# A change to a kernel

A Trainium2 kernel in Tile for eight cores. Each change is traced through the code before it is run; then its result is given, and at the end why.

## The inputs

From the reference program:

~~~python
kernel_name = 'mk_audio_tower_d1_tok_audfeat512_r4_853c15'
~~~

The reference program's inputs, by name, type and shape, before any split over the cores:

~~~text
x: bfloat16 [8, 64, 1000]
L0_tok_W1: bfloat16 [202, 808]
L0_tok_b1: bfloat16 [808]
L0_tok_W2: bfloat16 [808, 128]
L0_tok_b2: bfloat16 [128]
L0_attn_A: bfloat16 [32, 32]
L0_attn_B: bfloat16 [32, 128]
L0_attn_C: bfloat16 [128, 32]
L0_attn_D: bfloat16 [128]
L0_attn_log_dt: bfloat16 [128]
L0_attn_W_out: bfloat16 [128, 128]
L0_attn_b_out: bfloat16 [128]
L0_ffn_Wuz: bfloat16 [256, 128]
L0_ffn_buz: bfloat16 [256]
L0_ffn_Wwz: bfloat16 [256, 256]
L0_ffn_bwz: bfloat16 [256]
L0_ffn_Wur: bfloat16 [256, 128]
L0_ffn_bur: bfloat16 [256]
L0_ffn_Wwr: bfloat16 [256, 256]
L0_ffn_bwr: bfloat16 [256]
L0_ffn_Wu: bfloat16 [256, 128]
L0_ffn_bu: bfloat16 [256]
L0_ffn_Ww: bfloat16 [256, 256]
L0_ffn_bw: bfloat16 [256]
L0_ffn_Wo: bfloat16 [128, 256]
L0_ffn_bo: bfloat16 [128]
~~~

## The kernel

This version passes the check below. Lines that stand in the diff are not repeated here, as marked.

~~~python
import numpy as np
import ml_dtypes
import concourse.bass as bass
import concourse.tile as tile
from concourse import mybir
DT = mybir.dt
AF = mybir.ActivationFunctionType
OP = mybir.AluOpType
ET = mybir.EngineType
F32, F16, BF = DT.float32, DT.float16, DT.bfloat16
L = 320
CHUNKS = [(0, 16), (16, 32), (32, 64), (64, 128), (128, 192), (192, 256), (256, 320)]
NDBL = 19
PI = float(np.pi)
def input_shard_spec():
    return {"x": (("core_a", "core_b", "hbm"), None, None)}
def _dft_table():
    n = np.arange(200)[:, None].astype(np.float64)
    k = np.arange(101)[None, :].astype(np.float64)
    ph = 2 * np.pi * ((n * k) % 200) / 200
    c, s = np.cos(ph), -np.sin(ph)
    s[:, 0] = 0.0
    s[:, 100] = 0.0
    out = np.zeros((128, 2, 2, 2, 101), ml_dtypes.bfloat16)
    for i, m in enumerate((c, s)):
        hi = m.astype(ml_dtypes.bfloat16)
        lo = (m - hi.astype(np.float64)).astype(ml_dtypes.bfloat16)
        for j, w in enumerate((hi, lo)):
            out[:, 0, j, i] = w[:128]
            out[:72, 1, j, i] = w[128:]
    ident = np.eye(128, dtype=ml_dtypes.bfloat16)
    return np.concatenate([ident, out.reshape(128, -1)], axis=1)
def kernel(tc, ins, outs):
    nc = tc.nc
    from contextlib import ExitStack
    with ExitStack() as es:
        sb = es.enter_context(tc.sbuf_pool(name="sb", bufs=1))
        def T(shape, dt, name):
            return sb.tile(shape, dt, name=name)
        mm = nc.tensor.matmul
        V, A_, G = nc.vector, nc.scalar, nc.gpsimd
        table = nc.inline_tensor(_dft_table(), name="dfttab")
        tab = T([128, 128 + 808], BF, "tab")
        x_sb = T([128, 3, 256], BF, "x_sb")
        xr = ins["x"][:, :, :].flatten().rearrange("(t p) -> t p", p=200)
        ld = T([128, 128], BF, "ld")
        a_bf = T([32, 32], BF, "a_bf")
        b_bf = T([32, 128], BF, "b_bf")
        c_bf = T([128, 32], BF, "c_bf")
        d_bf = T([128, 1], BF, "d_bf")
        w1a = T([102, 808], BF, "w1a")
        w1b = T([101, 808], BF, "w1b")
        w2 = T([101, 8, 128], BF, "w2")
        b2bc = T([128, 128], BF, "b2bc")
        bobc = T([128, 128], BF, "bobc")
        wout = T([128, 128], BF, "wout")
        wn = {k: T([128, 2, 256], BF, "wn" + k) for k in "rzc"}
        un = {k: T([128, 2, 128], BF, "un" + k) for k in "rzc"}
        won = T([128, 256], BF, "won")
        biasL = T([128, 3, 256], BF, "biasL")
        boP = T([128, 128], BF, "boP")
        ab16, an16 = T([102, L], F16, "ab16"), T([101, L], F16, "an16")
        ones = T([128, 128], BF, "ones")
        nhalf = T([128, 1], F32, "nhalf")
        tiny = T([128, 1], F32, "tiny")
        G.memset(nhalf[:], -0.5)
        G.memset(tiny[:], 1e-30)
        G.memset(x_sb[:, :, 200:256], 0.0)
        G.memset(x_sb[64:128, 2, 0:200], 0.0)
        G.memset(ab16[96:102, :], 1.0 / 32)
        G.memset(boP[:], 0.0)
        G.memset(biasL[:], 0.0)
        G.memset(ones[:], 1.0)
# ... lines 74 to 82 stand in the diff
        sp.dma_start(out=w1a[0:101, :], in_=ins["L0_tok_W1"][0:101, :])
        sp.dma_start(out=w1a[101:102, :], in_=ins["L0_tok_b1"][:].unsqueeze(0))
        sp.dma_start(out=w2[:], in_=ins["L0_tok_W2"][:, :].rearrange("(c p) d -> p c d", p=101))
        sp.dma_start(out=b2bc[:], in_=ins["L0_tok_b2"][:].partition_broadcast(128))
        sp.dma_start(out=b_bf[:], in_=ins["L0_attn_B"][:, :])
        sp.dma_start(out=wout[:], in_=ins["L0_attn_W_out"][:, :])
        sp.dma_start(out=c_bf[:], in_=ins["L0_attn_C"][:, :])
        sp.dma_start(out=d_bf[:], in_=ins["L0_attn_D"][:].unsqueeze(1))
        sp.dma_start(out=bobc[:], in_=ins["L0_attn_b_out"][:].partition_broadcast(128))
        for k in "rzc":
            sp.dma_start(out=wn[k][:], in_=ins["L0_ffn_Ww" + suf[k]][:, :].rearrange("(h p) d -> p h d", p=128))
            sp.dma_start(out=un[k][:], in_=ins["L0_ffn_Wu" + suf[k]][:, :].rearrange("(h p) d -> p h d", p=128))
        for i, k in enumerate("rzc"):
            sp.dma_start(out=biasL[0:1, i, :], in_=ins["L0_ffn_bu" + suf[k]][:].unsqueeze(0))
            sp.dma_start(out=biasL[1:2, i, :], in_=ins["L0_ffn_bw" + suf[k]][:].unsqueeze(0))
        sp.dma_start(out=won[:], in_=ins["L0_ffn_Wo"][:, :])
        sp.dma_start(out=boP[0:1, :], in_=ins["L0_ffn_bo"][:].unsqueeze(0))
        idb = tab[:, 0:128]
        dft = tab[:, 128:].rearrange("p (k j i f) -> p k j i f", k=2, j=2, i=2)
        id16 = T([128, 128], F16, "id16")
        id32 = T([32, 32], F32, "id32")
        I2 = T([32, 32], F32, "I2")
        pk = es.enter_context(tc.psum_pool(name="pk", bufs=1))
        U = pk.tile([128, 512], F32, name="U")
        X = pk.tile([128, 512], F32, name="X")
        pro = ExitStack()
# ... lines 109 to 117 stand in the diff
        Rm = [T([32, 32], F32, f"Rm{i}") for i in range(3)]
        Pm = [T([32, 32], F32, f"Pm{i}") for i in range(2)]
        AbT, BbT = T([128, 128], F16, "AbT"), T([128, 128], F16, "BbT")
        b32 = T([32, 128], F32, "b32")
        qR, qP = pR[:32, 0:32], pP[:32, 0:32]
# ... lines 123 to 175 stand in the diff
        h = T([128, 3, 128], F32, "h")
        hb2 = T([128, 3, 128], F32, "hb2")
        x1 = T([128, 3, 128], F16, "x1")
        x1T = T([128, 384], F16, "x1T")
        nj = (128, 128, 64)
        def layernorm(dst, src, nm, eng=None):
            n = src.shape[0]
            p0 = src.base_partition() if callable(src.base_partition) else src.base_partition
            st = T([128, 6], F32, "st" + nm)
            ag = T([128, 2], F32, "ag" + nm)
            rs = T([128, 1], F32, "rs" + nm)
            ve = T([128, 1], F32, "ve" + nm)
            sl = slice(p0, p0 + n)
            ops = [
                lambda: V.bn_stats(st[sl, :], src),
                lambda: V.bn_aggr(ag[sl, :], st[sl, :]),
                lambda: V.tensor_scalar(ve[sl, :], ag[sl, 1:2], 1e-5, None, op0=OP.add),
                lambda: G.tensor_tensor(rs[sl, :], ve[sl, :], nhalf[sl, :], op=OP.pow),
                lambda: (eng or V).tensor_scalar(dst, src, ag[sl, 0:1], rs[sl, 0:1], op0=OP.subtract, op1=OP.mult),
            ]
            return ops
        slices = ((0, 128, (0,)), (128, L, (1, 2)))
        f = {}
# ... lines 199 to 313 stand in the diff
        hist = T([128, L + 1, 4], F32, "hist")
        V.memset(hist[:, 0, :], 0.0)
        hv = lambda t: hist[:, t, :].rearrange("p (m i) -> p m i", i=2)[:, :, 1]
        hs16 = T([128, 2, 384], F16, "hs16")
        G.memset(hs16[:], 0.0)
        WS = T([128, 2, 256], F16, "WS")
        two = lambda n, dt: [T([128, 2], dt, n + str(i)) for i in range(2)]
        z, rh = two("z", F32), two("rh", F16)
        four = lambda n: [T([128, 2, 2], F32, n + str(i)) for i in range(2)]
        om, cv = four("om"), four("cv")
        for t in om:
            G.memset(t[:], 0.0)
        flat = lambda x: x[:].rearrange("p m i -> p (m i)")
        c16 = two("c16", F16)
        vp = [T([128, 2, 2], F16, f"vp{i}") for i in range(2)]
        h1 = T([128, 3, 128], F32, "h1")
        x2 = [T([128, 128], F16, f"x2_{i}") for i in range(2)]
        for t in x2:
            G.memset(t[:], 0.0)
        x2T = [T([128, 64], F16, f"x2T_{i}") for i in range(2)]
        o32 = T([128, 128], F32, "o32")
        mine = T([128, 3, 128], BF, "mine")
        G.memset(mine[:], 0.0)
        started = set()
        def wmm(bank, col, w, kh, m, rhs):
            mm(bank[m][:, col:col + 1], w[:, kh, m * 128:(m + 1) * 128], rhs, start=False, stop=True, skip_group_check=True)
        def ssm_mm(k):
            if 0 < k < L:
                mm(U[:, k:k + 1], AbT[:], S[:, k - 1:k], start=False, stop=True, skip_group_check=True)
        def ssm_act(k):
            if k < L:
                A_.activation(S[:, k:k + 1], U[:, k:k + 1], AF.Tanh)
        def bulk(ci, which):
            t0, t1 = CHUNKS[ci]
            for i, k in enumerate("rzc"):
                if k not in which:
                    continue
                for m in range(2):
                    bk = PB[k][m]
                    st = (k, m) not in started
                    started.add((k, m))
                    mm(bk[:, t0:t1], UW[:, i, m * 128:(m + 1) * 128], x2T[ci % 2][:, 0:t1 - t0], start=st, stop=False, skip_group_check=True)
                    mm(bk[:, t0:t1], biasL[:, i, m * 128:(m + 1) * 128], ones[:, 0:t1 - t0], start=False, stop=True, skip_group_check=True)
        def post(ci):
            t0, t1 = CHUNKS[ci]
            j = t0 // 128
            p1 = t1 - j * 128
            p0 = 0 if t1 <= 32 else t0 - j * 128
            sl = slice(p0, p1)
            hh = h1[sl, j, :]
            xx = x2[ci % 2]
            ln = layernorm(xx[sl, :], hh, f"b{ci}", G)
            off = t0 - j * 128
            def a_mm():
                mm(X[:, 0:128], S[:, j * 128:(j + 1) * 128], WCT[:], start=True, stop=True)
            def a_add():
                V.tensor_tensor(hh, X[sl, 0:128], hb2[sl, j, :], op=OP.add)
            def tr():
                mm(X[:, 0:t1 - t0], xx[:], id16[:, off:off + t1 - t0], start=True, stop=True)
            def cp():
                A_.activation(x2T[ci % 2][:, 0:t1 - t0], X[:, 0:t1 - t0], AF.Copy)
            return [
                [("pe", a_mm), ("dve", a_add)],
                [("dve", ln[0])],
                [("dve", ln[1])],
                [("dve", ln[2])],
                [("pool", ln[3]), ("pool", ln[4])],
                [("pe", tr)],
                [("act", cp), ("pe", lambda: bulk(ci, "r"))],
                [("pe0", lambda: bulk(ci, "c")), ("pe", lambda: bulk(ci, "z"))],
            ]
        def outp(t0, t1):
            j = t0 // 128
            sl = slice(t0 - j * 128, t1 - j * 128)
            def cv():
                A_.activation(hs16[:, :, t0:t1], hist[:, t0 + 1:t1 + 1, :].rearrange("p t (m i) -> p m t i", i=2)[:, :, :, 1], AF.Copy)
            def om_():
                for kh in range(2):
                    mm(X[:, 0:128], hs16[:, kh, j * 128:(j + 1) * 128], WoT[:, kh, :], start=(kh == 0), stop=False)
                mm(X[:, 0:128], ones[:], boP[:], start=False, stop=True)
            def sg():
                A_.activation(o32[sl, :], X[sl, 0:128], AF.Sigmoid)
            def ad():
                G.tensor_tensor(mine[sl, j, :], o32[sl, :], h1[sl, j, :], op=OP.add)
            return [[("act", cv)], [("pe", om_)], [("act", sg)], [("pool", ad)]]
        sched = {}
        def place(start, items):
            for i, it in enumerate(items):
                for slot, f in it:
                    sched.setdefault((start + i, slot), []).append(f)
        def run(t, slot):
            for f in sched.get((t, slot), []):
# ... lines 406 to 415 stand in the diff
            CC = ps.tile([128, 2, 512], F32, name="CC")
            ZZ = ps.tile([128, 2, 512], F32, name="ZZ")
            PB = {k: (b[:, 0, :], b[:, 1, :]) for k, b in (("r", RR), ("c", CC), ("z", ZZ))}
            for it in post(0):
                for s in ("act", "pe", "pe0", "dve", "dve0", "pool"):
                    for slot, f in it:
                        if slot == s:
                            f()
            cur = nssm
            ci = 1
            tnow = 0
# ... lines 427 to 432 stand in the diff
                a, b = t % 2, 1 - t % 2
                RP = slice(408 + 2 * a, 410 + 2 * a)
                if t > 0:
                    for kh in range(2):
                        for m in range(2):
                            wmm(PB["r"], t, WS, kh, m, c16[b][:, kh:kh + 1])
                    ssm_act(cur)
                    cur += 1
                    for kh in range(2):
                        V.tensor_tensor(vp[b][:, kh, 1:2], om[b][:, kh, 1:2], c16[b][:, kh:kh + 1], op=OP.mult)
                    V.tensor_tensor_scan(hist[:, t, :], flat(om[b]), flat(cv[b]), 0.0, op0=OP.mult, op1=OP.add)
                    for kh, m in ((0, 1), (1, 0), (1, 1)):
                        wmm(PB["z"], t, W["z"], kh, m, vp[b][:, kh, 0:1])
                    ssm_mm(cur)
                    for kh in range(2):
                        for m in range(2):
                            wmm(PB["z"], t, W["z"], kh, m, vp[b][:, kh, 1:2])
                    A_.activation(RR[:, 0, RP], RR[:, :, t], AF.Sigmoid)
                    ssm_act(cur)
                    cur += 1
                    run(t, "dve0")
                    V.tensor_tensor(rh[a][:], RR[:, 0, RP], hv(t), op=OP.mult)
                A_.activation(om[a][:, 0, 1:2], ZZ[:, 0, t:t + 1], AF.Sigmoid, scale=-1.0)
                A_.activation(z[a][:], ZZ[:, :, t], AF.Sigmoid)
                A_.activation(om[a][:, 1, 1:2], ZZ[:, 1, t:t + 1], AF.Sigmoid, scale=-1.0)
                G.tensor_tensor(vp[a][:, :, 0], z[a][:], hv(t), op=OP.mult)
                G.tensor_tensor(cv[a][:, :, 1], z[a][:], hv(t), op=OP.mult)
                run(t, "pool")
                run(t, "pe0")
                ssm_mm(cur)
                if t > 0:
                    for m in range(2):
                        for kh in range(2):
                            wmm(PB["c"], t, W["c"], kh, m, rh[a][:, kh:kh + 1])
                if t < L - 1:
                    A_.activation(WS[:, 0, 192:256], W["r"][:, 0, 192:256], AF.Copy, scale=om[a][:, 0, 1:2])
                run(t, "act")
                for m in range(2):
                    A_.activation(c16[a][:, m:m + 1], PB["c"][m][:, t:t + 1], AF.Tanh)
                A_.activation(cv[a][:, :, 0], CC[:, :, t], AF.Tanh)
                run(t, "pe")
                if t < L - 1:
                    run(t, "dve")
                    V.tensor_scalar(WS[:, 0, 0:192], W["r"][:, 0, 0:192], om[a][:, 0, 1:2], None, op0=OP.mult)
                    V.tensor_scalar(WS[:, 1, :], W["r"][:, 1, :], om[a][:, 1, 1:2], None, op0=OP.mult)
                    for kh in range(2):
                        for m in range(2):
                            wmm(PB["r"], t + 1, W["r"], kh, m, vp[a][:, kh, 0:1])
                    wmm(PB["z"], t + 1, W["z"], 0, 0, vp[a][:, 0, 0:1])
                else:
                    run(t, "dve")
            a = (L - 1) % 2
            V.tensor_tensor_scan(hist[:, L, :], flat(om[a]), flat(cv[a]), 0.0, op0=OP.mult, op1=OP.add)
            for t in range(L, L + 8):
                for s in ("pe0", "act", "pe", "dve", "dve0", "pool"):
                    run(t, s)
            for it in outp(256, 320):
                for slot, f in it:
                    f()
        every = T([128, 8, 384], BF, "every")
        with tc.collective(replica_groups=[list(range(8))], shared_outs=[every[:]], sems=1) as cc:
            (recv,) = cc.sems
            cc.remote_dma_broadcast_einops(every[:], mine[:].rearrange("p a b -> p (a b)"), remote_sem=recv, repeat="R p f -> S p R f")
            cc.wait_inc(recv, 16, acquire=[every[:]])
        out = outs[0]
        ev = every[:].rearrange("p r (j d) -> p r j d", j=3)
        for j in range(2):
            (nc.sync if j else nc.scalar).dma_start(out=out[:, j * 128:(j + 1) * 128, :].rearrange("r p d -> p r d"), in_=ev[:, :, j, :])
        nc.sync.dma_start(out=out[:, 256:320, :].rearrange("r p d -> p r d"), in_=ev[:64, :, 2, :])
~~~

## The check

Each version is built for the chip and then run in the instruction-level simulator with its race detector on. The run must end, and the outputs must be finite and agree with the reference within bounds. A version can fail by a data race, a semaphore race, a deadlock, NaN or inf, wrong values, a read of memory that it has not written, or a refusal by the build. The simulator fills memory that was never written with NaN and refuses most reads of bytes that still belong to an earlier tile. Tile gives a tile its slot at its first write; tiles of one tag take their slots in the order in which the code first writes them, while other ready work may be reordered; a deadlock over slots is found when the kernel is built.

## Change 1, to the kernel above

~~~diff
--- before.py
+++ after.py
@@ -74,9 +74,10 @@
         suf = {"r": "r", "z": "z", "c": ""}
         sp, ac = nc.sync, nc.scalar
         sp.dma_start(out=ld[:], in_=ins["L0_attn_log_dt"][:].partition_broadcast(128))
-        ac.dma_start(out=tab[:], in_=table[:, :])
+        ac.dma_start(out=tab[:, 0:128], in_=table[:, 0:128])
         sp.dma_start(out=x_sb[:, 0, 0:200], in_=xr[0:128, :])
         sp.dma_start(out=a_bf[:], in_=ins["L0_attn_A"][:, :])
+        sp.dma_start(out=tab[:, 128:], in_=table[:, 128:])
         sp.dma_start(out=x_sb[:, 1, 0:200], in_=xr[128:256, :])
         sp.dma_start(out=x_sb[:64, 2, 0:200], in_=xr[256:320, :])
         sp.dma_start(out=w1b[:], in_=ins["L0_tok_W1"][101:202, :])
@@ -109,9 +110,8 @@
         pp = pro.enter_context(tc.psum_pool(name="pp", bufs=1))
         pR, pP, pRE, pIM, pH0, pH1 = [pp.tile([128, 512], F32, name="q" + n) for n in ("R", "P", "RE", "IM", "H0", "H1")]
         plan = []
-        def at(t, *fns):
-            for fn in fns:
-                plan.append((t, len(plan), fn))
+        def op(eng, dur, fn, r, w, pr, rel=0.0):
+            plan.append((eng, dur, fn, tuple(r.split()), tuple(w.split()), pr, rel))
         e, dts, mh = T([128, 128], F32, "e"), T([128, 1], F32, "dts"), T([128, 2], F32, "mh")
         M, Msq, Mq, MqT, Xm, XT, Zm, invT = [T([32, 32], F32, n) for n in ("M", "Msq", "Mq", "MqT", "Xm", "XT", "Zm", "invT")]
         ss, Dr = T([32, 1], F32, "ss"), T([32, 1], F32, "Dr")
@@ -123,53 +123,61 @@
         AX = mybir.AxisListType.X
         G.memset(AbT[:], 0.0)
         G.memset(BbT[:], 0.0)
-        at(11.1, lambda: A_.activation(e[:], ld[:], AF.Exp),
-           lambda: V.tensor_copy(id32[:], tab[:32, 0:32]),
-           lambda: V.tensor_scalar(e[:], e[:], 1e-4, 1.0, op0=OP.max, op1=OP.min),
-           lambda: V.reduce_sum(dts[:], e[:], axis=AX),
-           lambda: V.tensor_scalar(mh[:, 0:1], dts[:], -0.5 / 128, None, op0=OP.mult),
-           lambda: V.scalar_tensor_tensor(M[:], a_bf[:], mh[:32, 0:1], id32[:], op0=OP.mult, op1=OP.add),
-           lambda: V.tensor_tensor(Msq[:], M[:], M[:], op=OP.mult),
-           lambda: V.reduce_sum(ss[:], Msq[:], axis=AX),
-           lambda: G.tensor_tensor(Dr[:], ss[:], nhalf[:32, :], op=OP.pow))
-        at(13.5, lambda: V.tensor_scalar(mh[:, 1:2], dts[:], 1.0 / 128, None, op0=OP.mult),
-           lambda: V.tensor_scalar(I2[:], id32[:], 2.0, None, op0=OP.mult))
-        at(14.1, lambda: V.tensor_scalar(Mq[:], M[:], Dr[:, 0:1], None, op0=OP.mult),
-           lambda: V.transpose(MqT[:], Mq[:]))
-        TA = 14.7
-        at(TA, lambda: mm(qR, MqT[:], MqT[:], start=True, stop=True),
-           lambda: V.scalar_tensor_tensor(Rm[0][:], qR, -1.0 / 32, id32[:], op0=OP.mult, op1=OP.add),
-           lambda: V.tensor_tensor(Pm[0][:], Rm[0][:], id32[:], op=OP.add))
-        DA = 0.604
+        def vop(dur, fn, r, w, pr=0, rel=0.0):
+            op("DVE", dur, fn, r, w, pr, rel)
+        def pop(dur, fn, r, w, pr=0, rel=0.0):
+            op("PE", dur, fn, r, w, pr, rel)
+        def aop(dur, fn, r, w, pr=0, rel=0.0):
+            op("ACT", dur, fn, r, w, pr, rel)
+        def gop(dur, fn, r, w, pr=0, rel=0.0):
+            op("POOL", dur, fn, r, w, pr, rel)
+        scr = T([128, 2], F32, "scr")
+        aop(0.2, lambda: A_.activation(e[:], ld[:], AF.Exp), "", "e tbl", 0, 11.0)
+        vop(0.085, lambda: V.tensor_copy(id32[:], tab[:32, 0:32]), "", "id32", 0, 11.4)
+        vop(0.135, lambda: V.tensor_scalar(e[:], e[:], 1e-4, 1.0, op0=OP.max, op1=OP.min), "e", "e")
+        vop(0.2, lambda: V.reduce_sum(dts[:], e[:], axis=AX), "e", "dts")
+        vop(0.07, lambda: V.tensor_scalar(mh[:, 0:1], dts[:], -0.5 / 128, None, op0=OP.mult), "dts", "mh0")
+        vop(0.163, lambda: V.scalar_tensor_tensor(M[:], a_bf[:], mh[:32, 0:1], id32[:], op0=OP.mult, op1=OP.add), "mh0 id32", "M")
+        vop(0.1, lambda: V.tensor_tensor(Msq[:], M[:], M[:], op=OP.mult), "M", "Msq")
+        vop(0.1, lambda: V.reduce_sum(ss[:], Msq[:], axis=AX), "Msq", "ss")
+        gop(0.505, lambda: G.tensor_tensor(Dr[:], ss[:], nhalf[:32, :], op=OP.pow), "ss", "Dr")
+        vop(0.07, lambda: V.tensor_scalar(mh[:, 1:2], dts[:], 1.0 / 128, None, op0=OP.mult), "dts", "mh1", 3)
+        vop(0.085, lambda: V.tensor_scalar(I2[:], id32[:], 2.0, None, op0=OP.mult), "id32", "I2", 3)
+        vop(0.146, lambda: V.tensor_scalar(Mq[:], M[:], Dr[:, 0:1], None, op0=OP.mult), "M Dr", "Mq")
+        vop(0.1, lambda: V.transpose(MqT[:], Mq[:]), "Mq", "MqT")
+        pop(0.107, lambda: mm(qR, MqT[:], MqT[:], start=True, stop=True), "MqT", "qR")
+        vop(0.1, lambda: V.scalar_tensor_tensor(Rm[0][:], qR, -1.0 / 32, id32[:], op0=OP.mult, op1=OP.add), "qR id32", "R0")
+        vop(0.1, lambda: V.tensor_tensor(Pm[0][:], Rm[0][:], id32[:], op=OP.add), "R0 id32", "P0")
+        def upd(k):
+            b = (k + 1) % 3
+            pop(0.107, lambda: mm(qP, Rm[b][:], Pm[k % 2][:], start=True, stop=True), f"R{b} P{k % 2}", "qP")
+            vop(0.102, lambda: V.tensor_tensor(Pm[1 - k % 2][:], qP, Pm[k % 2][:], op=OP.add), f"qP P{k % 2}", f"P{1 - k % 2}")
         def dbl(k):
             a, b = k % 3, (k + 1) % 3
-            t = TA + DA * (k + 1)
-            at(t, lambda: mm(qR, Rm[a][:], Rm[a][:], start=True, stop=True))
+            pop(0.107, lambda: mm(qR, Rm[a][:], Rm[a][:], start=True, stop=True), f"R{a}", "qR")
             if k > 0:
-                upd(k - 1, t + 0.01)
-            at(t + 0.29, lambda: V.tensor_copy(Rm[b][:], qR))
-        def upd(k, t):
-            b = (k + 1) % 3
-            at(t, lambda: mm(qP, Rm[b][:], Pm[k % 2][:], start=True, stop=True))
-            at(t + 0.3, lambda: V.tensor_tensor(Pm[1 - k % 2][:], qP, Pm[k % 2][:], op=OP.add))
+                upd(k - 1)
+            vop(0.098, lambda: V.tensor_copy(Rm[b][:], qR), "qR", f"R{b}")
         for k in range(NDBL):
             dbl(k)
-        TE = TA + DA * (NDBL + 1)
-        upd(NDBL - 1, TE)
+        upd(NDBL - 1)
         P = Pm[NDBL % 2]
+        pn = f"P{NDBL % 2}"
         pB = pR[:, 64:96]
-        at(TE + 0.6, lambda: mm(qR, Mq[:], P[:], start=True, stop=True),
-           lambda: mm(qP, P[:], Mq[:], start=True, stop=True),
-           lambda: V.tensor_scalar(Xm[:], qR, 1.0 / 32, None, op0=OP.mult),
-           lambda: V.tensor_scalar(XT[:], qP, 1.0 / 32, None, op0=OP.mult))
-        at(TE + 1.2, lambda: mm(qR, MqT[:], Xm[:], start=True, stop=True),
-           lambda: V.tensor_tensor(Zm[:], I2[:], qR, op=OP.subtract))
-        at(TE + 1.8, lambda: mm(qP, Zm[:], XT[:], start=True, stop=True),
-           lambda: V.tensor_scalar(invT[:], qP, Dr[:, 0:1], None, op0=OP.mult))
-        at(TE + 2.4, lambda: mm(pB, b32[:], invT[:], start=True, stop=True),
-           lambda: V.scalar_tensor_tensor(AbT[:32, 0:32], invT[:], 2.0, id32[:], op0=OP.mult, op1=OP.subtract),
-           lambda: V.tensor_scalar(BbT[:, 0:32], pB, mh[:, 1:2], None, op0=OP.mult))
-        TS = TE + 3.1
+        pop(0.107, lambda: mm(qR, Mq[:], P[:], start=True, stop=True), "Mq " + pn, "qR")
+        pop(0.107, lambda: mm(qP, P[:], Mq[:], start=True, stop=True), "Mq " + pn, "qP")
+        vop(0.098, lambda: V.tensor_scalar(Xm[:], qR, 1.0 / 32, None, op0=OP.mult), "qR", "Xm")
+        vop(0.098, lambda: V.tensor_scalar(XT[:], qP, 1.0 / 32, None, op0=OP.mult), "qP", "XT")
+        pop(0.107, lambda: mm(qR, MqT[:], Xm[:], start=True, stop=True), "MqT Xm", "qR")
+        vop(0.102, lambda: V.tensor_tensor(Zm[:], I2[:], qR, op=OP.subtract), "I2 qR", "Zm")
+        pop(0.107, lambda: mm(qP, Zm[:], XT[:], start=True, stop=True), "Zm XT", "qP")
+        vop(0.158, lambda: V.tensor_scalar(invT[:], qP, Dr[:, 0:1], None, op0=OP.mult), "qP Dr", "invT")
+        pop(0.107, lambda: mm(pB, b32[:], invT[:], start=True, stop=True), "b32 invT", "qR")
+        vop(0.102, lambda: V.scalar_tensor_tensor(AbT[:32, 0:32], invT[:], 2.0, id32[:], op0=OP.mult, op1=OP.subtract), "invT id32", "AbT")
+        vop(0.158, lambda: V.tensor_scalar(BbT[:, 0:32], pB, mh[:, 1:2], None, op0=OP.mult), "qR mh1", "BbT")
+        gop(0.23, lambda: G.tensor_copy(id16[:], idb), "", "id16", 3, 12.0)
+        gop(0.23, lambda: G.tensor_copy(b32[:], b_bf[:]), "", "b32", 3, 16.0)
+        plan.insert(-3, plan.pop())
         xT = T([128, 2, 384], BF, "xT")
         xb = X[:, :].bitcast(BF)
         g16 = T([101, 8, L], F16, "g16")
@@ -199,115 +207,197 @@
         for q, (a, b, js) in enumerate(slices):
             for n in ("re2", "im2", "xa", "sx", "sy", "s", "r", "den", "rec", "w", "at", "iq", "m", "q0"):
                 f[n, q] = T([101, b - a], F32, f"{n}_{q}")
-        def dftmm(dst, i, a, b):
-            c = 0
-            for kh in range(2):
-                for j in range(2):
-                    mm(dst, dft[:, kh, j, i, :], xT[:, kh, a:b], start=(c == 0), stop=(c == 3))
-                    c += 1
-        def tok(q, tx, tc_, td, tq, ts, tr, txa, tsx, tsy, tden, tiq, trec, tw, tat, tan, tab_):
-            a, b, js = slices[q]
-            o, n = (0, 128) if q == 0 else (256, 256)
-            RE, IM = pRE[:101, a:b], pIM[:101, a:b]
-            F = lambda nm: f[nm, q][:]
-            for kh in range(2):
-                for i, j in enumerate(js):
-                    at(tx[i], lambda kh=kh, i=i, j=j: nc.tensor.transpose(xb[:, o + kh * n + i * 128:o + kh * n + i * 128 + 128], x_sb[:, j, kh * 128:kh * 128 + 128], idb))
-            at(tc_, lambda: A_.activation(xT[:, :, a:a + n], xb[:, o:o + 2 * n].rearrange("p (k c) -> p k c", k=2), AF.Copy))
-            at(td, lambda: dftmm(RE, 0, a, b), lambda: dftmm(IM, 1, a, b))
-            at(tq, lambda: A_.activation(F("re2"), RE, AF.Square), lambda: A_.activation(F("im2"), IM, AF.Square))
-            at(ts, lambda: (V if q == 0 else G).tensor_tensor(F("s"), F("re2"), F("im2"), op=OP.add))
-            at(txa, lambda: A_.activation(F("xa"), RE, AF.Abs))
-            at(tr, lambda: A_.activation(F("r"), F("s"), AF.Sqrt))
-            at(tsx, lambda: A_.activation(F("sx"), RE, AF.Sign, bias=tiny[:101, 0:1]))
-            at(tsy, lambda: A_.activation(F("sy"), IM, AF.Sign, bias=tiny[:101, 0:1]),
-               lambda: G.tensor_tensor(F("m"), F("sy"), F("sx"), op=OP.mult),
-               lambda: G.tensor_tensor(F("q0"), F("sy"), F("m"), op=OP.subtract))
-            at(tab_, lambda: A_.activation(ab16[0:101, a:b], F("r"), AF.Copy, scale=1.0 / 32))
-            at(tden, lambda: V.scalar_tensor_tensor(F("den"), F("r"), 1e-30, F("xa"), op0=OP.max, op1=OP.add))
-            at(tiq, lambda: V.tensor_tensor(F("iq"), IM, F("sx"), op=OP.mult))
-            for i, t in enumerate(trec):
-                at(t, lambda i=i: V.reciprocal(f["rec", q][:, i * 64:i * 64 + 64], f["den", q][:, i * 64:i * 64 + 64]))
-            at(tw, lambda: V.tensor_tensor(F("w"), F("iq"), F("rec"), op=OP.mult))
-            at(tat, lambda: A_.activation(F("at"), F("w"), AF.Arctan))
-            at(tan, lambda: V.scalar_tensor_tensor(an16[:, a:b], F("q0"), PI / 4, F("at"), op0=OP.mult, op1=OP.add))
-        def w1(q, t0, dt_, lag):
-            a, b, js = slices[q]
-            for m in range(8):
-                pm = (pH0, pH1, pRE, pIM)[m % 4][:101, 0:b - a]
-                er = T([101, b - a], F32, f"er{q}{m}")
-                at(t0 + dt_ * m, lambda m=m, pm=pm: mm(pm, w1a[:, m * 101:(m + 1) * 101], ab16[:, a:b], start=True, stop=False),
-                   lambda m=m, pm=pm: mm(pm, w1b[:, m * 101:(m + 1) * 101], an16[:, a:b], start=False, stop=True))
-                at(t0 + dt_ * m + 0.4, lambda pm=pm, er=er: A_.activation(er[:], pm, AF.Erf, scale=float(32 / np.sqrt(2))))
-                at(t0 + dt_ * m + lag, lambda m=m, pm=pm, er=er: V.scalar_tensor_tensor(g16[:, m, a:b], er[:], 1.0, pm, op0=OP.add, op1=OP.mult))
-        def w2ln(j, t):
+        class Tok:
+            def __init__(self, q):
+                self.q = q
+                self.a, self.b, self.js = slices[q]
+                self.pr = (1, 2)[q]
+                self.n = self.b - self.a
+                self.RE, self.IM = pRE[:101, self.a:self.b], pIM[:101, self.a:self.b]
+            def F(self, nm):
+                return f[nm, self.q][:]
+            def N(self, names):
+                return " ".join(x if x in ("pRE", "pIM", "X", "tbl") else f"{x}.{self.q}" for x in names.split())
+            def go(self, kind, dur, fn, r, w, rel=0.0):
+                op(kind, dur, fn, self.N(r), self.N(w), self.pr, rel)
+            def front(self):
+                q, a, b, js, F, RE, IM, go = self.q, self.a, self.b, self.js, self.F, self.RE, self.IM, self.go
+                o, n = (0, 128) if q == 0 else (256, 256)
+                def tr():
+                    for i, j in enumerate(js):
+                        for kh in range(2):
+                            nc.tensor.transpose(xb[:, o + kh * n + i * 128:o + kh * n + i * 128 + 128], x_sb[:, j, kh * 128:kh * 128 + 128], idb)
+                def dftmm(dst, i):
+                    c = 0
+                    for kh in range(2):
+                        for j in range(2):
+                            mm(dst, dft[:, kh, j, i, :], xT[:, kh, a:b], start=(c == 0), stop=(c == 3))
+                            c += 1
+                go("PE", 0.214 * len(js), tr, "", "X", (11.8, 12.9)[q])
+                go("ACT", 0.05 + n * 2 / 1200, lambda: A_.activation(xT[:, :, a:a + n], xb[:, o:o + 2 * n].rearrange("p (k c) -> p k c", k=2), AF.Copy), "X", "xT")
+                go("PE", self.n * 4 / 1200, lambda: dftmm(RE, 0), "xT", "pRE", (12.6, 12.6)[q])
+                go("PE", self.n * 4 / 1200, lambda: dftmm(IM, 1), "xT", "pIM")
+                d = 0.05 + self.n / 1200
+                go("ACT", d, lambda: A_.activation(F("re2"), RE, AF.Square), "pRE", "re2")
+                go("ACT", d, lambda: A_.activation(F("im2"), IM, AF.Square), "pIM", "im2")
+                if q == 0:
+                    go("DVE", 0.06 + self.n / 960, lambda: V.tensor_tensor(F("s"), F("re2"), F("im2"), op=OP.add), "re2 im2", "s")
+                else:
+                    go("POOL", 0.544, lambda: G.tensor_tensor(F("s"), F("re2"), F("im2"), op=OP.add), "re2 im2", "s")
+                go("ACT", d, lambda: A_.activation(F("xa"), RE, AF.Abs), "pRE", "xa")
+            def root(self):
+                F, go = self.F, self.go
+                d = 0.095 + self.n / 1200
+                go("ACT", d, lambda: A_.activation(F("r"), F("s"), AF.Sqrt), "s tbl", "r")
+            def mid(self):
+                q, a, b, F, RE, IM, go = self.q, self.a, self.b, self.F, self.RE, self.IM, self.go
+                d, dv, dp = 0.145 + self.n / 1200, 0.065 + self.n / 960, (0.41, 0.546)[q]
+                go("DVE", dv, lambda: V.scalar_tensor_tensor(F("den"), F("r"), 1e-30, F("xa"), op0=OP.max, op1=OP.add), "r xa", "den")
+                for i in range(self.n // 64):
+                    sl = slice(i * 64, i * 64 + 64)
+                    go("DVE", 0.469, lambda sl=sl: V.reciprocal(f["rec", q][:, sl], f["den", q][:, sl]), "den", f"rec{i}")
+                go("ACT", d, lambda: A_.activation(F("sx"), RE, AF.Sign, bias=tiny[:101, 0:1]), "pRE", "sx")
+                go("DVE", dv, lambda: V.tensor_tensor(F("iq"), IM, F("sx"), op=OP.mult), "pIM sx", "iq")
+                go("DVE", dv, lambda: V.tensor_tensor(F("w"), F("iq"), F("rec"), op=OP.mult), "iq " + " ".join(f"rec{i}" for i in range(self.n // 64)), "w")
+                go("ACT", d, lambda: A_.activation(F("sy"), IM, AF.Sign, bias=tiny[:101, 0:1]), "pIM", "sy")
+                go("POOL", dp, lambda: G.tensor_tensor(F("m"), F("sy"), F("sx"), op=OP.mult), "sx sy", "m")
+                go("POOL", dp, lambda: G.tensor_tensor(F("q0"), F("sy"), F("m"), op=OP.subtract), "sy m", "q0")
+                go("ACT", d - 0.05, lambda: A_.activation(ab16[0:101, a:b], F("r"), AF.Copy, scale=1.0 / 32), "r", "ab16")
+            def arc(self):
+                a, b, F, go = self.a, self.b, self.F, self.go
+                d, dv = 0.095 + self.n / 1200, 0.065 + self.n / 960
+                go("ACT", d, lambda: A_.activation(F("at"), F("w"), AF.Arctan), "w tbl", "at")
+                go("DVE", dv, lambda: V.scalar_tensor_tensor(an16[:, a:b], F("q0"), PI / 4, F("at"), op0=OP.mult, op1=OP.add), "q0 at", "an16")
+            def w1(self):
+                q, a, b = self.q, self.a, self.b
+                pr = (1, 4)[q]
+                for m in range(8):
+                    bi = m % 4
+                    pm = (pH0, pH1, pRE, pIM)[bi][:101, 0:b - a]
+                    bn = ("pH0", "pH1", "pRE", "pIM")[bi]
+                    er = T([101, b - a], F32, f"er{q}{m}")
+                    def mms(m=m, pm=pm):
+                        mm(pm, w1a[:, m * 101:(m + 1) * 101], ab16[:, a:b], start=True, stop=False)
+                        mm(pm, w1b[:, m * 101:(m + 1) * 101], an16[:, a:b], start=False, stop=True)
+                    op("PE", self.n * 2 / 1200, mms, f"ab16.{q} an16.{q} w1b", bn, pr)
+                    op("ACT", 0.05 + self.n / 1200, lambda pm=pm, er=er: A_.activation(er[:], pm, AF.Erf, scale=float(32 / np.sqrt(2))), bn + " tbl", f"er{m}.{q}", pr)
+                    op("DVE", 0.065 + self.n / 960, lambda m=m, pm=pm, er=er: V.scalar_tensor_tensor(g16[:, m, a:b], er[:], 1.0, pm, op0=OP.add, op1=OP.mult), f"er{m}.{q} {bn}", f"g{m}.{q}", pr)
+        def w2ln(j):
             n = nj[j]
+            q = min(j, 1)
+            pr = (1, 4, 4)[j]
             ph = (pH0, pH1, pRE)[j][:n, 384:512]
+            bn = ("pH0", "pH1", "pRE")[j]
             tb = X[:, 448:512].bitcast(F16)
             for m in range(8):
-                at(t, lambda m=m: mm(ph, g16[:, m, j * 128:j * 128 + n], w2[:, m, :], start=(m == 0), stop=(m == 7)))
+                op("PE", 0.107, lambda m=m: mm(ph, g16[:, m, j * 128:j * 128 + n], w2[:, m, :], start=(m == 0), stop=(m == 7)), f"g{m}.{q} {bn}", bn, pr, 18.0)
             ln = layernorm(x1[:n, j, :], h[:n, j, :], f"a{j}")
-            at(t + 1.1, lambda: V.scalar_tensor_tensor(h[:n, j, :], ph, 16.0, b2bc[:n, :], op0=OP.mult, op1=OP.add))
-            at(t + 1.5, ln[0], lambda: G.tensor_tensor(hb2[:n, j, :], h[:n, j, :], bobc[:n, :], op=OP.add))
-            at(t + 1.9, ln[1])
-            at(t + 2.2, ln[2], ln[3])
-            at(t + 3.0, ln[4])
-            at(t + 3.5, lambda: nc.tensor.transpose(tb[:, 0:n], x1[:n, j, :], id16[:n, :n]),
-               lambda: A_.activation(x1T[:, j * 128:j * 128 + n], tb[:, 0:n], AF.Copy))
-        def hbd(j, t):
-            n = nj[j]
-            at(t, lambda: mm(X[:n, 384:512], x1T[:, j * 128:j * 128 + n], WDT[:], start=True, stop=True),
-               lambda: V.tensor_tensor(hb2[:n, j, :], X[:n, 384:512], hb2[:n, j, :], op=OP.add))
-        tok(0, tx=(11.9,), tc_=12.3, td=12.8, tq=13.65, ts=13.97, txa=13.9, tr=14.25, tsx=15.5, tsy=16.2, tab_=16.25,
-            tden=TA + DA + 0.35, tiq=TA + DA * 5 + 0.3, trec=(TA + DA * 2 + 0.35, TA + DA * 3 + 0.35), tw=TA + DA * 5 + 0.35, tat=18.2, tan=TA + DA * 7 + 0.35)
-        tok(1, tx=(13.0, 13.1), tc_=13.3, td=13.7, tq=15.55, ts=15.6, txa=16.9, tr=16.4, tsx=17.0, tsy=18.7, tab_=18.5,
-            tden=TA + DA * 6 + 0.35, tiq=TA + DA * 6 + 0.36, trec=(TA + DA * 8 + 0.35, TA + DA * 13 + 0.35, TA + DA * 14 + 0.35),
-            tw=TA + DA * 15 + 0.35, tat=TA + DA * 15 + 0.8, tan=TA + DA * 16 + 0.35)
-        at(13.4, lambda: V.tensor_scalar(w1b[:], w1b[:], 1.0 / 16, None, op0=OP.mult))
-        at(15.0, lambda: G.tensor_copy(id16[:], idb))
-        at(18.0, lambda: G.tensor_copy(b32[:], b_bf[:]))
-        w1(0, TA + DA * 8 - 0.1, DA / 2, 0.85)
-        w2ln(0, TA + DA * 13 + 0.15)
-        w1(1, TA + DA * 17, 0.43, 0.9)
-        TB1 = TA + DA * 17 + 4.4
-        w2ln(1, TB1)
-        w2ln(2, TB1 + 0.9)
+            op("DVE", 0.202, lambda: V.scalar_tensor_tensor(h[:n, j, :], ph, 16.0, b2bc[:n, :], op0=OP.mult, op1=OP.add), bn, f"h{j}", pr)
+            op("DVE", 0.202, ln[0], f"h{j}", f"st{j}", pr)
+            op("POOL", 0.383, lambda: G.tensor_tensor(hb2[:n, j, :], h[:n, j, :], bobc[:n, :], op=OP.add), f"h{j}", f"hb{j}", pr + 1)
+            op("DVE", 0.075, ln[1], f"st{j}", f"ag{j}", pr)
+            op("DVE", 0.069, ln[2], f"ag{j}", f"ve{j}", pr)
+            op("POOL", 0.505, ln[3], f"ve{j}", f"rs{j}", pr)
+            op("DVE", 0.256, ln[4], f"rs{j} ag{j} h{j}", f"x1{j}", pr)
+            op("PE", 0.107, lambda: nc.tensor.transpose(tb[:, 0:n], x1[:n, j, :], id16[:n, :n]), f"x1{j} id16", "X", pr)
+            op("ACT", 0.158, lambda: A_.activation(x1T[:, j * 128:j * 128 + n], tb[:, 0:n], AF.Copy), "X", f"xt{j}", pr)
         W = {k: T([128, 2, 256], BF, "W" + k) for k in "rzc"}
         UW = T([128, 3, 256], BF, "UW")
         WoT, wtT = T([128, 2, 128], BF, "WoT"), T([128, 128], BF, "wtT")
         WDT, WCT = T([128, 128], F16, "WDT"), T([128, 128], F16, "WCT")
         d32 = T([128, 1], F32, "d32")
-        def wprep(k, t):
+        def wprep(k, rel):
             for ih in range(2):
                 for oh in range(2):
-                    at(t + 0.11 * (2 * ih + oh), lambda ih=ih, oh=oh: nc.tensor.transpose(xb[:, ih * 256 + oh * 128:ih * 256 + oh * 128 + 128], wn[k][:, oh, ih * 128:(ih + 1) * 128], idb))
-            at(t + 0.7, lambda: A_.activation(W[k][:].rearrange("p a b -> p (a b)"), xb[:, 0:512], AF.Copy))
-        def uprep(t):
+                    op("PE", 0.107, lambda ih=ih, oh=oh: nc.tensor.transpose(xb[:, ih * 256 + oh * 128:ih * 256 + oh * 128 + 128], wn[k][:, oh, ih * 128:(ih + 1) * 128], idb), "", "X", 3, rel)
+            op("ACT", 0.478, lambda: A_.activation(W[k][:].rearrange("p a b -> p (a b)"), xb[:, 0:512], AF.Copy), "X", "W" + k, 3)
+        def uprep(rel):
             for i, k in enumerate("rzc"):
                 for oh in range(2):
-                    at(t + 0.11 * (2 * i + oh), lambda i=i, k=k, oh=oh: nc.tensor.transpose(xb[:, i * 256 + oh * 128:i * 256 + oh * 128 + 128], un[k][:, oh, :], idb))
-            at(t + 0.9, lambda: A_.activation(UW[:].rearrange("p a b -> p (a b)"), xb[:, 0:768], AF.Copy))
-        def oprep(t):
+                    op("PE", 0.107, lambda i=i, k=k, oh=oh: nc.tensor.transpose(xb[:, i * 256 + oh * 128:i * 256 + oh * 128 + 128], un[k][:, oh, :], idb), "", "X", 3, rel)
+            for i in range(3):
+                op("ACT", 0.264, lambda i=i: A_.activation(UW[:, i, :], xb[:, i * 256:(i + 1) * 256], AF.Copy), "X", f"UW{i}", 3)
+        def oprep(rel):
             for kh in range(2):
-                at(t, lambda kh=kh: nc.tensor.transpose(xb[:, kh * 128:kh * 128 + 128], won[:, kh * 128:(kh + 1) * 128], idb))
-            at(t, lambda: nc.tensor.transpose(xb[:, 256:384], wout[:], idb))
-            at(t + 0.6, lambda: A_.activation(wtT[:], xb[:, 256:384], AF.Copy),
-               lambda: A_.activation(WoT[:].rearrange("p a b -> p (a b)"), xb[:, 0:256], AF.Copy),
-               lambda: G.tensor_copy(d32[:], d_bf[:]))
-            at(t + 1.0, lambda: mm(X[:32, 256:384], c_bf[:], wtT[:], start=True, stop=True))
-            at(t + 1.1, lambda: G.tensor_scalar(WDT[:], wtT[:], d32[:, 0:1], None, op0=OP.mult))
-            at(t + 1.35, lambda: V.tensor_copy(WCT[:32, :], X[:32, 256:384]))
-        wprep("r", 21.3)
-        wprep("z", 22.7)
-        wprep("c", 24.1)
-        uprep(25.4)
-        oprep(27.2)
-        hbd(0, TS + 0.6)
-        hbd(1, TB1 + 5.0)
-        hbd(2, TB1 + 5.6)
+                op("PE", 0.107, lambda kh=kh: nc.tensor.transpose(xb[:, kh * 128:kh * 128 + 128], won[:, kh * 128:(kh + 1) * 128], idb), "", "X", 3, rel)
+            op("PE", 0.107, lambda: nc.tensor.transpose(xb[:, 256:384], wout[:], idb), "", "X", 3, rel)
+            op("ACT", 0.158, lambda: A_.activation(wtT[:], xb[:, 256:384], AF.Copy), "X", "wtT", 3)
+            op("ACT", 0.264, lambda: A_.activation(WoT[:].rearrange("p a b -> p (a b)"), xb[:, 0:256], AF.Copy), "X", "WoT", 3)
+            op("POOL", 0.124, lambda: G.tensor_copy(d32[:], d_bf[:]), "", "d32", 3, rel)
+            op("PE", 0.107, lambda: mm(X[:32, 256:384], c_bf[:], wtT[:], start=True, stop=True), "wtT", "X", 3)
+            op("POOL", 0.574, lambda: G.tensor_scalar(WDT[:], wtT[:], d32[:, 0:1], None, op0=OP.mult), "wtT d32", "WDT", 3)
+            op("DVE", 0.198, lambda: V.tensor_copy(WCT[:32, :], X[:32, 256:384]), "X", "WCT", 3)
+        def hb_mm(j):
+            n = nj[j]
+            mm(X[:n, 384:512], x1T[:, j * 128:j * 128 + n], WDT[:], start=True, stop=True)
+        def hb_add(j):
+            n = nj[j]
+            V.tensor_tensor(hb2[:n, j, :], X[:n, 384:512], hb2[:n, j, :], op=OP.add)
         uB = lambda a, b: mm(U[:, a:b], BbT[:], x1T[:, a:b], start=(a == 0), stop=True, skip_group_check=True)
-        at(TS, lambda: uB(0, 128))
-        at(TB1 + 5.5, lambda: uB(128, L))
+        t0, t1 = Tok(0), Tok(1)
+        t0.front()
+        t1.front()
+        aop(1.335, lambda: A_.activation(scr[:, 0:1], nhalf[:], AF.Sqrt, scale=-1.0), "im2.0", "tbl", 1)
+        t0.root()
+        t1.root()
+        aop(1.335, lambda: A_.activation(scr[:, 1:2], nhalf[:], AF.Sigmoid), "", "tbl", 1)
+        vop(0.279, lambda: V.tensor_scalar(w1b[:], w1b[:], 1.0 / 16, None, op0=OP.mult), "", "w1b", 1, 13.8)
+        t0.mid()
+        t1.mid()
+        t0.arc()
+        t0.w1()
+        w2ln(0)
+        wprep("r", 21.0)
+        wprep("z", 22.0)
+        wprep("c", 23.2)
+        oprep(25.5)
+        uprep(24.5)
+        t1.arc()
+        t1.w1()
+        pop(0.107, lambda: uB(0, 128), "BbT xt0", "U")
+        pop(0.107, lambda: hb_mm(0), "xt0 WDT", "X", 3)
+        vop(0.202, lambda: hb_add(0), "X hb0", "hb0", 3)
+        def emit_plan():
+            n = len(plan)
+            deps = [set() for _ in range(n)]
+            lw, rd = {}, {}
+            for i, (eng, dur, fn, r, w, pr, rel) in enumerate(plan):
+                for x in r:
+                    if x in lw:
+                        deps[i].add((lw[x], 1))
+                for x in w:
+                    if x in lw:
+                        deps[i].add((lw[x], 0))
+                    for k in rd.get(x, ()):
+                        if k != i:
+                            deps[i].add((k, 0))
+                for x in r:
+                    rd.setdefault(x, []).append(i)
+                for x in w:
+                    lw[x] = i
+                    rd[x] = []
+            lat = {"PE": 0.197, "ACT": 0.165, "DVE": 0.145, "POOL": 0.2}
+            end, free, order = {}, dict.fromkeys(lat, 0.0), []
+            todo = list(range(n))
+            while todo:
+                cand = []
+                for i in todo:
+                    if all(d in end for d, _ in deps[i]):
+                        eng, dur, fn, r, w, pr, rel = plan[i]
+                        t = max([rel, free[eng]] + [end[d] + (0.0 if plan[d][0] == eng and (eng == "PE" or not raw) else lat[plan[d][0]]) for d, raw in deps[i]])
+                        cand.append((t, pr, i))
+                t0, p0, i0 = min(cand)
+                best = min((p, t, i) for t, p, i in cand if t <= t0 + 0.03 and plan[i][0] == plan[i0][0])
+                p, t, i = best
+                for t2, p2, i2 in cand:
+                    if plan[i2][0] == plan[i][0] and p2 < p and p2 <= 1 and t2 < t + plan[i][1] - (0.1 if p2 == 0 else 0.2):
+                        p, t, i = p2, t2, i2
+                eng, dur = plan[i][0], plan[i][1]
+                end[i] = free[eng] = t + dur
+                order.append((t, len(order), i))
+                todo.remove(i)
+            for t, _, i in sorted(order):
+                plan[i][2]()
         S = T([128, 384], F16, "S")
         G.memset(S[:], 0.0)
         G.memset(WCT[:], 0.0)
@@ -406,10 +496,13 @@
                 f()
         nssm = CHUNKS[0][1]
         for k in range(nssm):
-            at(TS + 0.4 + 0.424 * k, lambda k=k: ssm_mm(k), lambda k=k: ssm_act(k))
+            if k:
+                pop(0.027, lambda k=k: ssm_mm(k), "S AbT U", "U")
+            aop(0.052, lambda k=k: ssm_act(k), "U", "S")
+        w2ln(1)
+        w2ln(2)
         with tc.manual_schedule(engines={ET.PE, ET.Activation, ET.DVE, ET.Pool}):
-            for t, _, fn in sorted(plan, key=lambda p: p[:2]):
-                fn()
+            emit_plan()
             pro.close()
             ps = es.enter_context(tc.psum_pool(name="ps", bufs=1))
             RR = ps.tile([128, 2, 512], F32, name="RR")
@@ -427,6 +520,7 @@
             for ci in range(1, len(CHUNKS)):
                 done = (CHUNKS[ci][1] - nssm + 1) // 2
                 place(done, post(ci))
+            place(1, [[("pe", lambda: uB(128, L))], [("pe", lambda: hb_mm(1))], [("dve", lambda: hb_add(1))], [("pe", lambda: hb_mm(2))], [("dve", lambda: hb_add(2))]])
             for t0 in range(0, 256, 64):
                 place(t0 + 66 if t0 + 66 + 4 <= L else L, outp(t0, t0 + 64))
             for t in range(L):
~~~

### Trace

1. Hunks in order.
- Hunk 1 splits the table load: `tab[:, 0:128]` on the ACT queue, `tab[:, 128:]` on the SP queue.
- Hunk 2 replaces `at` with `op(eng, dur, fn, r, w, pr, rel)`, which appends to `plan` with resource names.
- Hunk 3 restates the 32x32 inverse chain (banks `pR`, `pP`, tiles `Rm`, `Pm`, `b32`, `id16`) with names, and ends in `plan.insert(-3, plan.pop())`.
- Hunk 4 rewrites the token part as class `Tok`, adds the activations into `scr` for table loads, rewrites `w2ln` and the weight preparation (banks `pRE`, `pIM`, `pH0`, `pH1`, `X`), and adds `emit_plan`.
- Hunk 5 names the first ssm steps, moves `w2ln(1)` and `w2ln(2)` after them, and calls `emit_plan()`.
- Hunk 6 places `uB(128, L)` and the `hb_mm`/`hb_add` pairs for j = 1, 2 into the main loop.

2. Hunk 1. Is any column of `tab` left unloaded? The width is 128 + 808; 0:128 and 128: cover it. `idb` and `id32` read the first piece, `dft` the second. Both loads are emitted before any reader, and Tile derives the waits. Closed.

3. How `emit_plan` orders. Walking `plan` in list order, a reader depends on `lw[x]`, the last writer already passed in the list. A writer depends on the earlier writer and on every earlier reader in `rd`. Therefore list order fixes the meaning: a reader listed before the only writer gets no edge from it, and the writer gets an edge from the reader. A dependent op has `t` at least `end[d]` for each listed dependency, so `sorted(order)` calls it later. Can the priority override break this? The override picks only from `cand`, whose dependencies are all in `end`. Dependencies therefore hold, provided that names and list order are right.

4. Hunk 3, first trips. `e`, `dts`, `mh0`, `M`, `Msq`, `ss`, `Dr`, `Mq`, `MqT` are each listed after the writer. k = 0: a = 0, b = 1; `qR` from `R0`, then the copy to `R1`. k = 1: `qR` from `R1`, `upd(0)` uses b = 1 and P0 to write P1, then the copy to `R2`. k = 18: a = 0, b = 1; `upd(17)` uses b = 18 % 3 = 0, then `R1` is written; the last `upd(18)` uses b = 19 % 3 = 1 and writes `P1`, and `Pm[19 % 2]` is `P1`. The chain agrees.

5. The tail of hunk 3. After `invT` the appended entries are: the matmul `mm(pB, b32[:], invT[:], ...)` with reads "b32 invT"; `AbT`; `BbT`; the `id16` copy; the `b32` copy. What does `plan.insert(-3, plan.pop())` do? The `pop()` argument removes the `b32` copy first, leaving [..., matmul, AbT, BbT, id16]. Index -3 of that list is the `AbT` entry, and `insert` puts the item before it. The list becomes [..., matmul, b32 copy, AbT, BbT, id16]. The copy stands after the matmul; index -4 would have been needed to precede it.

6. Consequence in `emit_plan`. At the matmul, "b32" is not in `lw`, so no edge from the copy exists. The matmul is recorded in `rd["b32"]`. At the copy, `rd["b32"]` holds the matmul, so the copy gets an edge on it. The copy's `rel` of 16.0 cannot help: it is not a candidate until the matmul has an `end`. The copy's `t` is at least that end, so its function is called strictly later. The order is forced whatever the durations.

7. Does something else write `b32`? It is made by `T([32, 128], F32, "b32")`. The DMA fills `b_bf`, a different tile; the memsets shown name `AbT`, `BbT`, `S`, `WCT` and others, not `b32`. The only write is `G.tensor_copy(b32[:], b_bf[:])`. The hidden lines 74 to 82 and 109 to 117 precede the creation of `b32`; lines 123 to 175 are the ones shown in hunk 3, and 199 to 313 appear in hunk 4 without a `b32`. Lines 406 to 415 and 427 to 432 are likewise covered by the hunks' context or stand there. No earlier write exists.

8. So the matmul into `pR[:, 64:96]` takes as stationary operand a tile that has never been written when the instruction is traced. Tile orders accesses by program order, so the later copy becomes a write after the read, not its producer. The bytes are unwritten, with NaN in them; `BbT`, then U and all outputs would inherit them if the read were let through.

9. Remaining names, briefly. `id16` is listed before the `w2ln` transposes that read it. `w1b` scaling is listed before `t0.w1()`. `w1` writes `pH0`, `pH1`, `pRE`, `pIM` bank by bank and `N` keeps `pRE` and `pIM` shared between the two `Tok`s, so `t1.front()` and `t0.w1()` on one bank are ordered.

10. Accumulation. Could a `start=True` of another group fall inside the eight separate `w2ln` matmuls? The PSUM page of the Trainium skill says a first matmul clears bits over the whole bank in the written quadrants. For j = 0 the eight write "pH0", and `t1.w1()` comes later in the list on "pH0", so write-after-write edges keep it out. For j = 1, 2 all `w1` entries precede them. Closed.

11. Hunk 6. `uB(128, L)` runs at t = 1, after `x1T` columns 128 to 319 are emitted in the plan. With `start=False`, U's bits there are clear since `uB(0, 128)` used `start=True` over that bank, so it overwrites. `hb_add(1)` lands at step 3 and `hb_add(2)` at step 5; the first placed `post` starts at (32 - 16 + 1) // 2 = 8. `X` is therefore free.

12. Weighing. One fault is certain on every schedule: the matmul on `b32` is issued ahead of the only write of `b32`. It involves no timing chance, no loop of waits (the matmul does not wait on the copy) and no illegal operand. NaN further on would be its consequence, and a refusal when the read is traced would be the same fault found sooner. The forecast is a failure as a read of memory never written.

Verdict before the run: it reads memory that it has not written, or goes out of bounds (chance of passing: 3 in 100).

### Result

The version read memory that it had not written, or went out of bounds.

~~~text
concourse.bass_interp.WorkerFailure: Worker process crashed during simulation: 1 (exit code 1), 2 (exit code 1), 3 (exit code 1), 4 (exit code 1), 5 (exit code 1), 6 (exit code 1), 7 (exit code 1), 8 (exit code 1)
Worker 1 raised RuntimeError: Attempt to read data for sbuf tensor b32_200 (id: 56) accessed memory that's uninitialized
(The other workers' errors are in this exception's `raised`, and on stderr.)
~~~

## Trying a fix

Steps 5 to 7 found this fault. The sbuf tensor `b32_200` (id 56), which worker 1 reports as uninitialized, is the tile `b32` read by the `pB` matmul; `plan.insert(-3, plan.pop())` set it off. The repair has to list the copy ahead of that matmul.

~~~diff
--- before.py
+++ after.py
@@ -178,5 +178,5 @@
         gop(0.23, lambda: G.tensor_copy(id16[:], idb), "", "id16", 3, 12.0)
         gop(0.23, lambda: G.tensor_copy(b32[:], b_bf[:]), "", "b32", 3, 16.0)
-        plan.insert(-3, plan.pop())
+        plan.insert(-4, plan.pop())
         xT = T([128, 2, 384], BF, "xT")
         xb = X[:, :].bitcast(BF)
~~~

After the pop the list ends in matmul, `AbT`, `BbT`, `id16`, so index -4 puts the `b32` copy before the matmul. `emit_plan` then gives the matmul an edge from the copy, whatever the durations. The patch adds no tile and no instruction, so no space total changes. The remaining risk is a fault hidden behind the early stop; the printed names for `id16`, `w1b`, `X` and the `pH0` to `pIM` banks show writers listed before readers. Chance of passing: 90 in 100.

The patched version passed the check.

The run confirms that listing the copy ahead of the matmul ends the unwritten read, and that no further fault stops the check; the patched version was not run on a chip. It cures the fault: the one added edge is the true dependency of the read on its write. No overlap and no part of the change is given up. Hunks 1, 5 and 6 were never tested alone, so the run does not prove each of them.

## Why change 1 failed

The deciding rule is in `emit_plan`: a reader gets an edge only from a writer already in `lw`, and a writer listed later is made to wait for the reader through `rd`. A listing slip therefore reverses the order instead of merely loosening it.

In the passing kernel the copy stood at `at(18.0, ...)` and the matmul at TE + 2.4 = 29.18; sorting by time put the copy first.

A chip's result would be unreliable too, though this is not run: the matmul would multiply whatever those bytes held, and `BbT` feeds U and the outputs.

The trace in hindsight. Step 5 decided it, counting the list after the pop, and step 6 showed that the edge is reversed. One statement is false. Step 7 says that the lines "appear in hunk 4 without a `b32`". Hunk 4 removes `at(18.0, lambda: G.tensor_copy(b32[:], b_bf[:]))`, the very line that protected the passing kernel; only the new lines are free of `b32`. The conclusion about the changed version stands. Other numbers recount: `upd(18)` uses `R1` and writes `P1`, `hb_add(2)` lands at 5, and the first placed `post` starts at 8. The failing run settles that the unwritten read is met first. The patched version keeps the code of steps 9 to 11 and passes with it.

To carry over. When a hand-written scheduler derives edges from list order, check that each named read has its writer earlier in the list. Count a negative `insert` index after the `pop()` in its arguments has shortened the list.
